# A change to a kernel

A Trainium2 kernel in Tile. Each change is traced through the code before it is run; then its result is given, and at the end why.

## The inputs

The reference program's inputs, by name, type and shape:

~~~text
x: float32 [2, 256, 256]
ctx_1024: float32 [2, 4096, 256]
mask_BxS2_bk0: bool [2, 4096]
mask_BxS2_ik0: int32 [2, 4096]
L0_xattn_Wq: float32 [256, 256]
L0_xattn_bq: float32 [256]
L0_xattn_Wk: float32 [256, 256]
L0_xattn_bk: float32 [256]
L0_xattn_Wv: float32 [256, 256]
L0_xattn_bv: float32 [256]
L0_xattn_Wo: float32 [256, 256]
L0_xattn_bo: float32 [256]
L0_attn_scale1: float32 [256]
L0_attn_scale2: float32 [256]
L0_attn_gamma: float32 [256]
L0_attn_qkv_w: float32 [768, 256]
L0_attn_proj_w: float32 [256, 256]
L0_attn_proj_b: float32 [256]
L0_attn_conv1_w: float32 [512, 256]
L0_attn_conv1_b: float32 [512]
L0_attn_conv2_w: float32 [256, 512]
L0_attn_conv2_b: float32 [256]
L0_ffn_w1_w: float32 [1024, 256]
L0_ffn_w1_s: float32 [1024]
L0_ffn_w2_w: float32 [1024, 256]
L0_ffn_w2_s: float32 [1024]
L0_ffn_h1_w: float32 [1024, 1024]
L0_ffn_h1_s: float32 [1024]
L0_ffn_h2_w: float32 [1024, 1024]
L0_ffn_h2_s: float32 [1024]
L0_ffn_w3_w: float32 [256, 1024]
L0_ffn_w3_s: float32 [256]
L1_xattn_Wq: float32 [256, 256]
L1_xattn_bq: float32 [256]
L1_xattn_Wk: float32 [256, 256]
L1_xattn_bk: float32 [256]
L1_xattn_Wv: float32 [256, 256]
L1_xattn_bv: float32 [256]
L1_attn_Wq: float32 [256, 256]
L1_attn_Wk: float32 [256, 256]
L1_attn_Wv: float32 [256, 256]
L1_attn_gamma: float32 [1]
L1_ffn_gate_w: float32 [8, 256]
L1_ffn_w_gate: float32 [8, 128, 256]
L1_ffn_w_up: float32 [8, 128, 256]
L1_ffn_w_down: float32 [8, 256, 128]
L2_xattn_Wq: float32 [256, 256]
L2_xattn_bq: float32 [256]
L2_xattn_Wk: float32 [256, 256]
L2_xattn_bk: float32 [256]
L2_xattn_Wv: float32 [256, 256]
L2_xattn_bv: float32 [256]
L2_attn_W_k: float32 [256, 256]
L2_attn_W_v: float32 [256, 256]
L2_attn_W_o: float32 [256, 256]
L2_ffn_router_w: float32 [256, 8]
L2_ffn_router_b: float32 [8]
L2_ffn_routed_w1: float32 [8, 256, 128]
L2_ffn_routed_w3: float32 [8, 256, 128]
L2_ffn_routed_w2: float32 [8, 128, 256]
L2_ffn_shared_w1: float32 [2, 256, 128]
L2_ffn_shared_w3: float32 [2, 256, 128]
L2_ffn_shared_w2: float32 [2, 128, 256]
L3_xattn_q_w: float32 [256, 256]
L3_xattn_q_b: float32 [256]
L3_xattn_k_w: float32 [256, 256]
L3_xattn_k_b: float32 [256]
L3_xattn_v_w: float32 [256, 256]
L3_xattn_v_b: float32 [256]
L3_attn_Wq: float32 [256, 256]
L3_attn_Wk: float32 [256, 256]
L3_attn_Wv: float32 [512, 256]
L3_attn_Wg: float32 [512, 256]
L3_attn_Wo: float32 [256, 512]
L3_attn_gnorm_w: float32 [128]
L3_ffn_wq: float32 [256, 256]
L3_ffn_bq: float32 [256]
L3_ffn_wk: float32 [256, 256]
L3_ffn_bk: float32 [256]
L3_ffn_wv: float32 [256, 256]
L3_ffn_bv: float32 [256]
L3_ffn_wo: float32 [256, 256]
L3_ffn_bo: float32 [256]
L3_ffn_ln1_g: float32 [256]
L3_ffn_ln1_b: float32 [256]
L3_ffn_ln2_g: float32 [256]
L3_ffn_ln2_b: float32 [256]
L3_ffn_wr: float32 [256, 8]
L3_ffn_w1: float32 [8, 256, 1024]
L3_ffn_b1: float32 [8, 1024]
L3_ffn_w2: float32 [8, 1024, 256]
L3_ffn_b2: float32 [8, 256]
~~~

## The kernel

This version passes the check below. Parts that the changes do not touch are left out, as marked.

~~~python
from contextlib import ExitStack, contextmanager
import numpy as np
import concourse.bacc as bacc
import concourse.bass as bass
import concourse.tile as tile
from concourse import mybir
from concourse.bass_utils import run_bass_kernel_spmd
F32 = mybir.dt.float32
F32R = mybir.dt.float32r
U8 = mybir.dt.uint8
I32 = mybir.dt.int32
AF = mybir.ActivationFunctionType
ALU = mybir.AluOpType
AX = mybir.AxisListType
PSUM = bass.MemoryType.PSUM
DRAM = bass.MemoryType.DRAM
P = 128
B, S, D, L = 2, 256, 256, 4096
# ... lines 19 to 28 left out
def half_swapped(w):
    return np.roll(w.reshape(4, 2, 32, -1), 1, axis=1).reshape(w.shape)
# ... lines 31 to 167 left out
    slot = np.broadcast_to(p.astype(np.float32), (P, P))
# ... lines 169 to 193 left out
    at, places = 0, {}
# ... lines 195 to 198 left out
COL_AT, NCOL = _places([(n, k) for n, k, _ in COLS])
ROW_AT, NROW = _places([(n, k) for n, k, _ in ROWS])
CONST_AT, NCONST = _places([(n, c.shape[1]) for n, c in _consts()])
def host_arrays(a):
    w = np.zeros((len(SLOTS), P, SLOT), np.float32)
    for i, parts in enumerate(SLOTS):
        at = 0
        for _, r, n, layout in parts:
# ... lines 207 to 213 left out
    return {
# ... lines 215 to 221 left out
        "rows": np.concatenate([a[key].reshape(-1) for _, _, key in ROWS])[None, :],
        "consts": np.ascontiguousarray(np.concatenate([c for _, c in _consts()], axis=1)),
    }
class Pair:
    def __init__(self, h, l, both=None):
        self.h, self.l, self.both = h, l, both
    def __getitem__(self, at):
        return Pair(self.h[at], self.l[at])
    def rearrange(self, *a, **k):
        return Pair(self.h.rearrange(*a, **k), self.l.rearrange(*a, **k))
# ... lines 232 to 234 left out
class Lane:
    def __init__(self, top, name, side):
        self.top, self.name, self.side = top, name, side
        self.tc, self.nc, self.ins = top.tc, top.nc, top.ins
        self.sm = top.ctx.enter_context(self.tc.tile_pool(name=f"{name}sm", bufs=2))
        self.n, self.flip = 0, 0
        self.mm_tags, self.mm_turn = ["mm"], 0
        self.score_tags, self.score_turn = [(self, "mm")], 0
        self.mm_from = None
    def t(self, pool, shape, tag, dt=F32, **k):
        self.n += 1
        return pool.tile(shape, dt, tag=tag, name=f"{self.name}{tag}_{self.n}", **k)
    def t2(self, pool, shape, tag, **k):
        both = self.t(pool, [shape[0], 2] + list(shape[1:]), tag, F32R, **k)
        return Pair(both[:, 0], both[:, 1], both)
    @contextmanager
    def pool(self, name, **k):
        with self.tc.tile_pool(name=f"{self.name}{name}", side=self.side, **k) as pool:
            yield pool
    def mm(self):
        if self.mm_from is not None:
            return self.mm_from()
        self.mm_turn = (self.mm_turn + 1) % len(self.mm_tags)
        return self.t(self.ps, [P, 512], self.mm_tags[self.mm_turn])
    def mm2(self):
        return self.mm().rearrange("p (a n) -> p a n", a=2)
    @staticmethod
    def slot(name):
        return next((i, s) for i, s in enumerate(SLOTS) if s[0][0] == name)
    def weights(self, *names, lo=None):
# ... lines 265 to 267 left out
        used = sum(r * n for _, r, n, _ in parts)
# ... lines 269 to 272 left out
        got, at = [], 0
        for _, r, n, _ in parts:
# ... lines 275 to 278 left out
    def weights_in(self, pool):
        self.wp, own = pool, self.wp
        yield
        self.wp = own
    def weights_plain(self, name, pool):
        i, ((_, r, n, _),) = self.slot(name)
# ... lines 285 to 288 left out
        at = COL_AT[name][0] + i
        return self.top.cols[:, at : at + n]
    def row(self, name, pool, tag=None):
        at, n = ROW_AT[name]
        r = self.t(pool, [P, n], tag or f"row_{name}", bufs=1)
        self.nc.sync.dma_start(r, self.ins["rows"][0:1, at : at + n].to_broadcast([P, n]))
        return r
    def const(self, pool, name):
        at, n = CONST_AT[name]
# ... lines 298 to 320 left out
    def mm3(self, out, a, b, start, stop, tie=lambda inst: None):
        for i, (x, y) in enumerate(((a.h, b.h), (a.h, b.l), (a.l, b.h))):
            tie(self.nc.tensor.matmul(out, lhsT=x, rhs=y, start=start and i == 0, stop=stop and i == 2))
# ... lines 324 to 348 left out
        ps = self.mm2()
# ... lines 350 to 371 left out
        ps = self.mm2()
# ... lines 373 to 377 left out
        ps = self.mm2()
# ... lines 379 to 384 left out
        ps = self.proj_t(w, xT, 0)
# ... lines 386 to 394 left out
    def add_rows(self, x, row, pool, tag="xb"):
        xb = self.t(pool, [P, 2, D], tag, bufs=1)
        self.nc.gpsimd.tensor_tensor(xb, x, self.pair(row), ALU.add)
        return xb
    def dram(self, shape, name):
        return self.t(self.top.dram, shape, name)
    ADD = 3 * HD
    def to_dram(self, pair, dst):
        self.nc.sync.dma_start(dst.rearrange("r m p n -> p r m n"), pair.both.bitcast(F32))
    def rows_from(self, x, at, n, src, step=1):
        to = x[at : at + step * (n - 1) + 1 : step].bitcast(F32)
        self.nc.sync.dma_start(to, src.bitcast(F32) if src.dtype == F32R else src)
    def stack(self, x, src, heads, parts, at=0, step=1):
# ... lines 408 to 414 left out
        for at, k in ones:
# ... lines 416 to 418 left out
    def shift_rows(self, mp, nm, qs, step=1):
        nc, n = self.nc, nm.shape[2]
        both = self.t(self.sm, [P, 2, 2, n], f"sh_both{n}", F32R)
        nc.vector.tensor_copy(both[:, :, 0, :], nm)
        nc.vector.tensor_sub(both[:, :, 1, :], nm, both[:, :, 0, :].bitcast(F32))
        both = both.bitcast(F32)
        def rest(tie=lambda inst: None):
            ps = self.mm()
            for t in range(2):
                tie(nc.tensor.transpose(ps[: 2 * n, t * P : (t + 1) * P], both[:, t, :, :].rearrange("p a j -> p (a j)"), self.top.eye))
# ... lines 429 to 433 left out
    def mh_scores(self, mp, keys, queries, scale, tie=lambda inst: None):
        nc = self.nc
        p = self.t(mp, [P, GRP, S], "p", bufs=self.p_bufs)
        for a in range(0, GRP, 2):
            ps = self.score()
            for j in range(2):
                tie(nc.tensor.matmul(ps[:, j, :], lhsT=keys(a + j), rhs=queries(a + j), start=True, stop=True))
            self.last_exp = nc.scalar.activation(p[:, a : a + 2, :], ps, AF.Exp, scale=scale)
        return p
    def mh_values(self, p, v, acc, start, stop, after=None, tie=lambda inst: None):
        for j in range(GRP):
            inst = self.nc.tensor.matmul(acc[STRIP * j : STRIP * j + v(j).shape[1], :S], lhsT=v(j), rhs=p[:, j, :], start=start, stop=stop)
            tie(inst)
# ... lines 447 to 449 left out
    def score(self):
        self.score_turn = (self.score_turn + 1) % len(self.score_tags)
        lane, tag = self.score_tags[self.score_turn]
        return lane.t(lane.ps, [P, 512], tag).rearrange("p (a n) -> p a n", a=2)
    def mh_finish(self, g, acc, o, full=True):
# ... lines 455 to 462 left out
        def rest(tie=lambda inst: None):
            ps = self.mm()
            for t in range(2):
                tie(nc.tensor.transpose(ps[:, t * P : (t + 1) * P], oT[:, t * P : (t + 1) * P], self.top.eye))
# ... lines 467 to 489 left out
class Perceiver:
    def __init__(self, ctx, tc, ins, out):
        self.ctx, self.tc, self.nc, self.ins, self.out = ctx, tc, tc.nc, ins, out
        pool = lambda name, **k: ctx.enter_context(tc.tile_pool(name=name, **k))
# ... lines 494 to 504 left out
    CK = 256
    def x_queries(self, n, x):
        k, nc = self.a, self.nc
        pre, scale = f"x{n}", (1.0 / 16.0, 1.0, 4.0)[n]
        wq, wk = k.weights(f"{pre}.wq", f"{pre}.wk")
        qkT = self.x.t2(self.xq, [P, 2, S], "qkT", bufs=2)
        qb, fill = (self.x.t(self.x.sm, [P, 2], tag) for tag in ("qb", "fill"))
        with k.pool("xq", bufs=1) as ap:
            xnT = k.transposed(k.layernorm(x, ap), ap, "xnT")
            qf = k.t(ap, [P, 2, S], "qf")
            ps = k.proj_t(wq, xnT, 0)
            for m in range(2):
                nc.scalar.activation(qf[:, m, :], ps[:, m, :], AF.Identity, bias=k.col(f"{pre}.bq", m))
            qT = k.t2(ap, [P, 2, S], "qT")
            k.split(qT, qf)
            k.split(qkT, k.proj_t(wk, qT, 0), scale=scale)
            psb = k.mm()
            for i in range(2):
                for c in range(2):
                    nc.tensor.matmul(psb[:, i : i + 1], lhsT=qf[:, c, i * P : (i + 1) * P], rhs=k.col(f"{pre}.bk", c), start=c == 0, stop=c == 1)
            nc.vector.tensor_scalar(qb, psb[:, :2], scale, None, ALU.mult)
            if n == 0:
                nc.vector.tensor_scalar(fill, qb, -1.0, -1.0e9, ALU.mult, ALU.add)
        return qkT, qb, fill
    def xattn_mean(self, xp, n, b, queries):
# ... lines 530 to 537 left out
        tie = Turns(self.tc).put
        raw, kx, vx, gone, score, exps, turned = {}, {}, {}, {}, {}, {}, {}
        least, most, total, o = ([None, None] for _ in range(4))
# ... lines 541 to 555 left out
        def parts(name, got, u):
            got[u] = []
            for h, r in enumerate(raw.pop((name, u))):
                both = k.t(xp, [P, 2, 2, self.CK], name, F32R, bufs=self.KV_BUFS[name])
                x = Pair(both[:, 0], both[:, 1])
# ... lines 561 to 566 left out
        def scores(i):
# ... lines 568 to 581 left out
            for h in range(n_h):
                for c in range(2):
                    k.mm3(score[i][:, h * self.CK : (h + 1) * self.CK], qkT[:, c, q * P : (q + 1) * P], kx[u][h][:, c, :], c == 0, c == 1, tie)
            if q == 1 and u in prep:
                self.prep(xp, b, u, kx[u], *w3)
        def greatest(i):
            u, q = divmod(i, 2)
            if masked:
                tie(nc.vector.copy_predicated(score[i], gone[u], fill[:, q : q + 1].to_broadcast([P, self.UN])))
            nm = k.t(k.sm, [P, 1], f"nm{q}")
            tie(nc.vector.tensor_reduce(nm, score[i], axis=AX.X, op=ALU.max, negate=True))
            if u:
                tie(nc.vector.tensor_scalar(nm, nm, least[q], None, ALU.min))
            least[q] = nm
        def exponents(i):
            u, q = divmod(i, 2)
            p, su = k.t(xp, [P, self.UN], "p", bufs=2), k.t(k.sm, [P, 1], f"su{q}", bufs=4)
            tie(nc.scalar.activation(p, score.pop(i), AF.Exp, bias=least[q], accum_out=su))
            top, down = k.t(k.sm, [P, 1], f"top{q}"), None
            tie(nc.vector.tensor_scalar(top, least[q], -1.0, qb[:, q : q + 1], ALU.mult, ALU.add))
            if u:
                down = k.t(k.sm, [P, 1], f"down{q}")
                tie(nc.scalar.activation(down, top, AF.Exp, bias=most[q], scale=-1.0))
            most[q], exps[i] = top, (p, su, down)
        def turn(i):
            p, pst = exps[i][0], k.t(k.ps, [P, 512], "mm")
            for t in range(n_t):
                tie(nc.tensor.transpose(pst[:, t * P : (t + 1) * P], p[:, t * P : (t + 1) * P], self.eye))
            turned[i] = k.t2(xp, [P, self.UN], "pT", bufs=2)
            tie(nc.scalar.copy(turned[i].h, pst))
            return lambda: tie(nc.vector.tensor_sub(turned[i].l, pst, turned[i].h))
        def values(i):
            u, q = divmod(i, 2)
            (_, su, down), pT = exps.pop(i), turned.pop(i)
            acc = k.t(k.ps, [P, 512], "mm")[:, :D]
            for t in range(n_t):
                k.mm3(acc, pT[:, t * P : (t + 1) * P], vx[u][t // 2][:, t % 2, :], t == 0, t == n_t - 1, tie)
            if u == 0:
                o[q], total[q] = k.t(xp, [P, D], f"o{q}", bufs=1), su
                tie(nc.vector.tensor_copy(o[q], acc))
            else:
                tie(nc.vector.tensor_scalar(su, total[q], down, su, ALU.mult, ALU.add))
                tie(nc.vector.scalar_tensor_tensor(o[q], o[q], down, acc, ALU.mult, ALU.add))
                total[q] = su
        steps = 2 * n_u
        for i in range(steps + 2):
            rest = lambda: None
            if i < steps:
                scores(i)
            if 1 <= i <= steps:
                rest = turn(i - 1)
            if i < steps:
                greatest(i)
            rest()
            if i < steps:
# ... lines 637 to 639 left out
        ps = k.mm2()
# ... lines 641 to 649 left out
    def xattn(self, xp, n, b, x, queries):
# ... lines 651 to 654 left out
        if n == 0:
            wv, wo = k.weights("x0.wv", "x0.wo")
            xb = k.add_rows(x, k.row("x0.bo", xp, "bias"), xp, "xn")
            oT = k.proj_t_split(wv, oT, xp, "kvk", bias="x0.bv", bufs=2)
            w = wo
        else:
            (w,) = k.weights(f"{pre}.wv")
            xb = k.add_rows(x, k.row(f"{pre}.bv", xp, "bias"), xp, "xn")
        nc.vector.tensor_add(y, k.proj(w, oT), xb)
        return y
    def prep_alone(self, xp, b, units, bufs=None):
# ... lines 666 to 670 left out
        for u in units:
            kx = []
            for h in range(self.UN // self.CK):
                at = b * L + u * self.UN + h * self.CK
                both = k.t(xp, [P, 2, 2, self.CK], "kx", F32R, bufs=bufs or self.KV_BUFS["kx"])
                kx.append(Pair(both[:, 0], both[:, 1]))
# ... lines 677 to 679 left out
            k.mm_tags = ["mm", "mm", "pr"]
            self.prep(xp, b, u, kx, *w3, bufs=1 if bufs else 2)
            k.mm_tags = ["pr"]
    def prep(self, xp, b, u, kx, wk, wv, bufs=2):
        k, nc = self.x, self.nc
        for m in range(2):
            ps = k.mm()
# ... lines 687 to 715 left out
    def l0_attn(self, k, b, x, wp=None):
# ... lines 717 to 722 left out
        with k.pool("a0", bufs=1) as ap:
# ... lines 724 to 728 left out
            xb = k.add_rows(xn, bp, ap)
# ... lines 730 to 736 left out
            for i in range(2):
                ps = k.mm()
# ... lines 739 to 755 left out
            for i in range(2):
                ps = k.mm()
# ... lines 758 to 773 left out
            nc.vector.tensor_add(y, u, xb)
# ... lines 775 to 829 left out
    def tanh_half(self, g, ps, m=None):
# ... lines 831 to 837 left out
    def l1_attn(self, b, x):
        k, nc = self.a, self.nc
        wq, wk = k.weights("a1.wq", "a1.wk")
        (wv,) = k.weights("a1.wv")
        with k.pool("a1", bufs=1) as ap:
            gamma = k.row("a1.gamma", ap)
            xn = k.layernorm(x, ap)
            xnT = k.transposed(xn, ap, "xnT")
            fT = k.proj_t_split(wq, xnT, ap, "fT")
            gT = k.proj_t_split(wk, xnT, ap, "gT")
            h = k.t2(ap, [P, 2, D], "h")
            k.split(h, k.proj(wv, xnT))
            base = k.t(ap, [P, 2, D], "base")
            nc.gpsimd.tensor_tensor(base, x, xn, ALU.add)
            out = self.new_x(b)
            ps = k.proj([fT[:, c, :] for c in range(2)], gT)
            nm = k.t(k.sm, [P, 2], "nm2")
            nc.vector.tensor_reduce(nm, ps, axis=AX.X, op=ALU.max, negate=True)
            p = k.t(ap, [P, 2, S], "p")
            su = k.t(k.sm, [P, 2], "su2")
            for t in range(2):
                nc.scalar.activation(p[:, t, :], ps[:, t, :], AF.Exp, bias=nm[:, t : t + 1], accum_out=su[:, t : t + 1])
            ri = k.t(k.sm, [P, 2], "ri2")
            nc.vector.reciprocal(ri, su)
            pT = k.transposed(p, ap, "pT")
            pso = k.proj([h[:, s, :] for s in range(2)], pT)
            u = k.t(ap, [P, 2, D], "u")
            for t in range(2):
                nc.vector.tensor_scalar(u[:, t, :], pso[:, t, :], ri[:, t : t + 1], gamma, ALU.mult, ALU.mult)
            nc.gpsimd.tensor_tensor(out, u, base, ALU.add)
        return out
    def logits(self, k, xnT, gate, bias=None, out=None):
        w = k.col(gate, 0, 16).rearrange("p (c e) -> p c e", c=2)
        ps = k.mm()[:, :16].rearrange("p (t e) -> p t e", t=2)
# ... lines 872 to 881 left out
    def wide(v):
        return v.unsqueeze(2).to_broadcast([P, v.shape[1], 8])
    def first_max(self, v, tag, hot=None):
        k, nc, nt = self.a, self.nc, v.shape[1]
        mx = k.t(k.sm, [P, nt], f"fm{nt}_{tag}")
        nc.vector.reduce_max(mx, v, axis=AX.X)
        at = k.t(k.sm, [P, nt, 8], f"fm{nt}_at")
        nc.vector.tensor_tensor(at, v, self.wide(mx), ALU.is_equal)
        nc.vector.tensor_mul(at, at, self.first.unsqueeze(1).to_broadcast([P, nt, 8]))
        most = k.t(k.sm, [P, nt], f"fm{nt}_most")
        nc.vector.reduce_max(most, at, axis=AX.X)
        if hot is None:
            hot = k.t(k.sm, [P, nt, 8], f"fm{nt}_hot_{tag}")
        nc.vector.tensor_tensor(hot, at, self.wide(most), ALU.is_equal)
# ... lines 896 to 901 left out
    def along(self, fp, g):
        k, nc = self.a, self.nc
        ps = k.mm()
# ... lines 905 to 923 left out
            nc.vector.scalar_tensor_tensor(u, psu, 0.5, g, ALU.mult, ALU.mult)
        else:
            nc.gpsimd.tensor_tensor(g, g, gate, ALU.mult)
            nc.vector.tensor_mul(u, psu, g)
        k.split(h, u)
    def experts_weights(self, g, u, d):
        k = self.a
        wg, wu = [None, None], [None, None]
        for i in range(2):
            (wg[i],) = k.weights(f"{g}.{i}")
            (wu[i],) = k.weights(f"{u}.{i}")
        return wg, wu, lambda: k.weights(f"{d}.0")[0] + k.weights(f"{d}.1")[0]
    def l1_ffn(self, b, x):
        k, nc = self.a, self.nc
        wg, wu, wd = self.experts_weights("f1.wg", "f1.wu", "f1.wd")
        with k.pool("f1", bufs=2) as fp:
            xn = k.layernorm(x, fp)
            xf = k.t(fp, [P, 2, S], "xf", bufs=1)
            k.copy(xf, k.transpose2(xn, 0))
            top, hot = self.first_max(self.logits(k, xf, "f1.gate"), "a")
            gates = self.along(fp, hot)
            rw = k.t(k.sm, [P, 2], "rw")
            nc.scalar.activation(rw, top, AF.Tanh, scale=0.5)
            nc.vector.tensor_scalar(rw, rw, 0.5, 0.5, ALU.mult, ALU.add)
            xs = k.t(fp, [P, 2, D], "xs", bufs=1)
            for i in range(2):
                nc.vector.tensor_scalar(xs[:, i, :], xn[:, i, :], rw[:, i : i + 1], None, ALU.mult)
            xsT = k.transposed(xs, fp, "xsT")
            h = k.t2(fp, [P, 8, S], "h", bufs=1)
            for e in range(0, 8, 2):
                self.glu(fp, h[:, e : e + 2, :], wg[e // 4], wu[e // 4], xsT, e % 4, gates[:, e : e + 2, :])
# ... lines 955 to 962 stand in the diff
            xnT = k.transposed(k.layernorm(x, ap), ap, "xnT")
            sel = k.const(ap, "sq").rearrange("p (m h) -> p m h", m=2)
            diag = k.const(ap, "diag")
            k.mh_tiles(ap)
            ks = [k.stack_tile(ap, f"k{i}", S, [(k.ADD, 2)]) for i in range(2)]
            qs = [k.stack_tile(ap, f"q{i}", S, [(k.ADD + 2, 2)]) for i in range(2)]
            qT = k.t2(ap, [P, 2, S], "qT")
            sq = k.t(ap, [P, 2, S], "o")
            ps = k.proj_t(wk, xnT, 0)
            nc.scalar.activation(sq, ps, AF.Square)
            k.split(qT, ps)
            q_d = k.dram([2, 2, P, S], f"a2q{b}")
            k.to_dram(qT, q_d)
            ps = k.mm()
            for m in range(2):
                nc.tensor.matmul(ps[:HEADS, :S], lhsT=sel[:, m, :], rhs=sq[:, m, :], start=m == 0, stop=m == 1)
            sqs = k.t2(ap, [HEADS, S], "sqs")
            k.split(sqs, ps[:HEADS, :S])
            sqd = k.dram([2, HEADS, S], f"a2s{b}")
            for i, part in enumerate((sqs.h, sqs.l)):
                nc.sync.dma_start(sqd[i], part.bitcast(F32))
            v = k.t(ap, [P, 2, HEADS, STRIP], "v")
            nc.gpsimd.memset(v, 0.0)
            nc.gpsimd.memset(v[:, :, :, HD], 1.0)
            k.copy(v[:, :, :, :HD], k.proj(wk, xnT).rearrange("p t (h d) -> p t h d", d=HD))
            bd = k.t(ap, [P, 2, P], "bd")
            ps = k.mm2()
            for c in range(2):
                for d in range(2):
                    k.mm3(ps[:, c, :], wk[d][:, c * P : (c + 1) * P], wv[d], d == 0, d == 1)
            for c in range(2):
# ... lines 994 to 997 left out
            for g in range(4):
                k4, q4 = ks[g % 2], qs[g % 2]
                g4 = slice(GRP * g, GRP * g + GRP)
                k.stack(k4, q_d, g4, k.KEYS)
                k.stack(q4, q_d, g4, k.QUERIES)
                k.rows_from(q4, k.ADD, 2, sqd[:, g4, :])
                k.rows_from(k4, k.ADD + 2, 2, sqd[:, g4, :])
                acc = k.mm()
                ps = [k.mh_scores(ap, lambda j: k4[:, j, t * P : (t + 1) * P], lambda j: q4[:, j, :], 0.5) for t in range(2)]
# ... lines 1007 to 1018 left out
    def l2_ffn(self, b, x):
        k, nc = self.a, self.nc
        s1, s3 = k.weights("f2.s1", "f2.s3")
        (s2,) = k.weights("f2.s2")
        w1, w3, w2 = self.experts_weights("f2.w1", "f2.w3", "f2.w2")
        with k.pool("f2", bufs=2) as fp:
            br = k.row("f2.br", fp)
            xf = k.t(fp, [P, 2, S], "xf", bufs=1)
            xnT = k.transposed(k.layernorm(x, fp), fp, "xnT", plain=xf)
            lg = self.logits(k, xf, "f2.gate", bias=br)
            v1, hot1 = self.first_max(lg, "a")
            v2, hot2 = self.first_max(self.without(lg, hot1), "b")
            d = k.t(k.sm, [P, 2], "gd")
            nc.vector.tensor_sub(d, v2, v1)
            nc.scalar.activation(d, d, AF.Exp)
            g1 = k.t(k.sm, [P, 2], "g1")
            nc.vector.tensor_scalar(g1, d, 1.0, None, ALU.add)
            nc.vector.reciprocal(g1, g1)
            g2 = k.t(k.sm, [P, 2], "g2")
            nc.vector.tensor_mul(g2, d, g1)
            g8 = k.t(k.sm, [P, 2, 8], "g8")
            nc.vector.tensor_mul(g8, hot1, self.wide(g1))
            h2 = k.t(k.sm, [P, 2, 8], "gh")
            nc.vector.tensor_mul(h2, hot2, self.wide(g2))
            nc.vector.tensor_add(g8, g8, h2)
            gates = self.along(fp, g8)
            h = k.t2(fp, [P, 10, S], "h", bufs=1)
            self.glu(fp, h[:, 0:2, :], s1, s3, xnT, 0)
            for e in range(0, 8, 2):
                self.glu(fp, h[:, 2 + e : 4 + e, :], w1[e // 4], w3[e // 4], xnT, e % 4, gates[:, e : e + 2, :])
            out = self.new_x(b)
            nc.vector.tensor_add(out, k.proj([s2[0], s2[1]] + w2(), h), x)
        return out
    N_C = L // 1024
    HALF = 64
    PARTS = 4
    MASK, SHIFT = 3, 7
# ... lines 1056 to 1065 stand in the diff
        def tile(tag, n):
            return k.t(self.early if at < self.N_C else self.late, [P, GRP, n], tag, F32R, bufs=1)
        if c == 0 and i < self.Q_SETS:
            x = tile(f"q{i}", S)
            nc.gpsimd.tensor_copy(x, self.unmask.unsqueeze(1).to_broadcast([P, GRP, S]))
            self.x3_q.append(x)
        if at < self.RING:
            x = tile(f"k{at}", 512)
            nc.gpsimd.memset(x.bitcast(F32), 1.0)
            self.x3_k.append(x)
        return self.x3_q[i % self.Q_SETS], self.x3_k[at % self.RING]
    def gone_keys(self):
        k, nc = self.a, self.nc
        d = k.t(self.dram, [B, L], "gone_d", U8)
        g = k.t(self.fix, [B * L // P, P], "gone", U8)
        nc.sync.dma_start(g, self.ins["keep"].rearrange("b (k p) -> (b k) p", p=P))
        nc.vector.tensor_scalar(g, g, 0.0, None, ALU.is_equal)
        nc.sync.dma_start(d.rearrange("b (k p) -> (b k) p", p=P), g)
        return d
    def masks(self):
        k, nc = self.a, self.nc
        with k.pool("mask", bufs=1) as mp:
            mi = k.t(mp, [B * L // P, P], "mi", I32)
            nc.sync.dma_start(mi, self.ins["drop"].rearrange("b (k p) -> (b k) p", p=P))
            mf = k.t(mp, [B * L // P, P], "mf")
            nc.vector.tensor_scalar(mf, mi, 0.0, -BIG, ALU.is_gt, ALU.mult)
            nc.sync.dma_start(self.md.rearrange("b (k p) -> (b k) p", p=P), mf)
            for b in range(B):
                src = self.md[b : b + 1, :].rearrange("a (u n) -> (a u) n", n=512).unsqueeze(1).to_broadcast([L // 512, GRP, 512])
                nc.sync.dma_start(self.mk_d[b], src)
            fill = k.t(mp, [4, 2048], "fill")
            nc.gpsimd.memset(fill, 1.0)
            nc.sync.dma_start(self.fill_d, fill)
    def x3_queries(self, b, x):
        k = self.a
        (wq,) = k.weights("x3.wq")
        with k.pool("x3q", bufs=1) as ap:
            xnT = k.transposed(k.layernorm(x, ap), ap, "xnT")
            k.to_dram(k.proj_t_split(wq, xnT, ap, "qT", bias="x3.bq"), self.q_d[b])
    def l3_xattn(self, xs):
        k, nc = self.x, self.nc
        n_c = self.N_C
        n = B * GRP * n_c
        state, out, full, later = {}, {}, [], []
        tie, step, steps = lambda inst: None, 1, iter(())
        def place(at):
# ... lines 1112 to 1118 stand in the diff
            if c == 0:
                for h in range(2):
                    at = h * self.HALF
                    for r, part in enumerate(k.QUERIES):
                        src = self.q_d[b, part].rearrange("m (h d) n -> d (m h) n", d=HD)
                        k.rows_from(q4, at + r, HD, src[:, g4, :], self.PARTS)
                    if i >= self.Q_SETS:
                        k.rows_from(q4, at + self.SHIFT, 2, self.zeros, self.PARTS)
                state[i] = q4, k.t(self.early, [P, 2, GRP, 2 * n_c], "pm", bufs=2), []
            q4, pm, ks = state[i]
            u2 = slice(2 * c, 2 * c + 2)
            for r, src in ((0, self.kh_d), (1, self.kh_d), (2, self.kl_d)):
                nc.sync.dma_start(k4[r :: self.PARTS].bitcast(F32), src[b, u2, :, g4, :].rearrange("u d j n -> (u d) j n"))
            nc.sync.dma_start(k4[self.MASK :: self.HALF].bitcast(F32), self.mk_d[b, u2])
# ... lines 1133 to 1152 stand in the diff
                nc.vector.tensor_reduce(nm, pm, axis=AX.X, op=ALU.max, negate=True)
                rest = k.shift_rows(self.early, nm, [(q4, h * self.HALF + self.SHIFT) for h in range(2)], self.PARTS)
                later.append([self.LATER, lambda: rest(tie)])
            yield
        def exponents(at, s, values):
            _, _, c, i = place(at)
            q4, _, ks = state[i]
            p = k.t(xp, [P, 2, GRP, S], "p", bufs=k.p_bufs)
            for a in range(0, GRP, 2):
                advance()
                ps = [k.score() for _ in range(2)]
                for j in range(2):
                    for h in range(2):
                        rows = slice(h * self.HALF, (h + 1) * self.HALF)
                        tie(nc.tensor.matmul(ps[h][:, j, :], lhsT=ks[c][rows, a + j, s * P : (s + 1) * P], rhs=q4[rows, a + j, :], start=True, stop=True))
                exps = [nc.scalar.activation(p[:, h, a : a + 2, :], ps[h], AF.Exp, scale=0.25) for h in range(2)]
                if values:
                    finish(*values.pop(0))
            return [(p[:, h], at, s, h, exps[h]) for h in range(2)]
        def finish(p, at, s, h, after):
            b, g, c, i = place(at)
            if s + h == 0:
                v = k.t(xp, [P, 2, 4, GRP, HD + 1], "v", bufs=3)
                nc.sync.dma_start(v.rearrange("p u k j r -> p (u k j r)"), self.v_d[b, g, :, 2 * c : 2 * c + 2].rearrange("p u n -> p (u n)"))
                state["v"] = v
            v, end = state["v"], c == n_c - 1 and s == 3 and h == 1
            k.mh_values(p, lambda j: v[:, h, s, j, :], acc, c + s + h == 0, end, after, tie)
            if end:
                if g == 0:
                    out[b] = self.new_x(b)
                rest = k.mh_finish(g, acc, out[b])
                later.append([self.LATER, lambda: finished(rest, b, g)])
        def finished(rest, b, g):
            rest(tie)
            at = slice(64 * g, 64 * g + 64)
            o = out[b][:, :, at]
            nc.gpsimd.tensor_tensor(o, o, xs[b][:, :, at], ALU.add)
            nc.gpsimd.tensor_tensor(o, o, k.pair(bv[:, at]), ALU.add)
            if g == GRP - 1:
                full.append((b, out[b]))
        def advance(n=1):
            for _ in range(n):
                next(steps, None)
                for x in later[:]:
                    x[0] -= 1
                    if not x[0]:
                        later.remove(x)
                        x[1]()
# ... lines 1201 to 1230 stand in the diff
                if full:
                    yield full.pop()
            advance(self.STEPS - 8)
        for x in last:
# ... lines 1235 to 1246 stand in the diff
            self.tc.add_manual_dep(inst.ins, self.tied.ins.name, order, reason="in turn")
        self.tied = inst
    @staticmethod
    def a3_weights(k):
        w = k.weights("a3.wq", "a3.wqs") + k.weights("a3.wk", "a3.wks")
        return w + k.weights("a3.wv") + k.weights("a3.wg")
    def l3_attn(self, k, b, x, w=None):
        nc = self.nc
        wq, wqs, wk, wks, wv, wg, *wo = w or self.a3_weights(k)
        with k.pool("a3", bufs=1) as ap:
            xnT = k.transposed(k.layernorm(x, ap), ap, "xnT")
            cos, sin = k.const(ap, "cos"), k.const(ap, "sin")
            decay = k.const(ap, "decay").rearrange("p (t h n) -> p t h n", t=2, h=4)
            gn = k.row("a3.gn", ap)
            rot = []
            for i, (w, s) in enumerate(((wq, wqs), (wk, wks))):
                r = k.t(ap, [P, 2, S], f"rot{i}")
                u = k.t(ap, [P, 2, S], "u")
                nc.vector.tensor_mul(u, k.proj_t(w, xnT, 0), k.pair(cos))
                v = k.t(ap, [P, 2, S], "w")
                nc.vector.tensor_mul(v, k.proj_t(s, xnT, 0), k.pair(sin))
                nc.gpsimd.tensor_tensor(r, u, v, ALU.add)
                rot.append(r)
            qT, kT = rot
            v = k.t(ap, [P, 2, 512], "v")
            gg = k.t(ap, [P, 2, 512], "gg")
            for i in range(2):
                for w, dst in ((wv, v), (wg, gg)):
                    ps = k.mm()
                    for c in range(2):
                        k.mm3(ps, xnT[:, c, i * P : (i + 1) * P], w[c], c == 0, c == 1)
# ... lines 1278 to 1296 left out
            for t in range(2):
                ps = k.mm().rearrange("p (h n) -> p h n", h=4)
# ... lines 1299 to 1304 left out
                nc.vector.reduce_sum(ss, sq, axis=AX.X)
# ... lines 1306 to 1329 left out
        for at in (2, 9, 10, 17, 19):
# ... lines 1331 to 1349 left out
    def l3_ffn_attn(self, k, b, x, w, rows, tiles, picks, out):
        nc = self.nc
        wq, wk, wv, wo = w
        with k.pool("f3a", bufs=1) as ap:
            xn, hn = k.layernorm(x, ap, second=("hn", 1 + 1e-5, 1e-10))
            qs, ks, v = tiles
            bv, bo, g2, c2 = rows
# ... lines 1357 to 1364 left out
            def products(at, rows, left, right):
                both = k.t(k.ps, [P, 1024], "f").rearrange("p (h a n) -> p h a n", h=2, a=2)
                for a in range(2):
                    for h in range(2):
                        r = slice(h * self.HALF, h * self.HALF + rows)
                        nc.tensor.matmul(both[:, h, a, :], lhsT=left(r, at + a), rhs=right(r, at + a), start=True, stop=True)
                return both
            for at in range(0, HEADS // 2, 4):
                nm = k.t(k.sm, [P, 2, 2, 4], "sh_nm8")
                for t in range(2):
                    for a in range(0, 4, 2):
                        both = products(at + a, k.ADD, lambda r, j: qs[r, j, t * P : (t + 1) * P], lambda r, j: ks[r, j, :])
                        nc.vector.tensor_reduce(nm[:, t, :, a : a + 2], both, axis=AX.X, op=ALU.max, negate=True)
# ... lines 1378 to 1380 left out
                ps = k.mm()
# ... lines 1382 to 1387 left out
            for g in range(HEADS // GRP):
                acc, ps = k.mm(), []
                for t in range(2):
                    both = products(2 * g, k.ADD + 2, lambda r, j: ks[r, j, t * P : (t + 1) * P], lambda r, j: qs[r, j, :])
                    p = k.t(ap, [P, 2, 2, S], "p", bufs=k.p_bufs)
                    nc.scalar.activation(p.rearrange("p a h n -> p h a n"), both, AF.Exp, scale=0.25)
# ... lines 1394 to 1397 left out
            xb = k.add_rows(xn, bo, ap, "hn")
            oT = k.transposed(o, ap, "hT")
            y = k.t(ap, [P, 2, D], "hTs")
            nc.vector.tensor_add(y, k.proj(wo, oT), xb)
# ... lines 1402 to 1412 left out
    def route(self, lg, tri, ones, pool):
# ... lines 1414 to 1416 left out
        mx, _ = self.first_max(lg, "a", m[:, :, 0, :])
        self.first_max(self.without(lg, m[:, :, 0, :]), "b", m[:, :, 1, :])
        mf = k.t(pool, [P, 8], "r_mf")
        nc.vector.reduce_sum(mf, m[:, :, 0, :].rearrange("p t e -> p e t"), axis=AX.X)
        n = k.mm()[:, : NT * 16].rearrange("p (t i e) -> p t i e", t=NT, i=2)
# ... lines 1422 to 1431 left out
        pr = sm("r_pr", 8)
        nc.vector.tensor_sub(pr, lg, self.wide(mx))
        nc.scalar.activation(pr, pr, AF.Exp)
        su = sm("r_su")
        nc.vector.reduce_sum(su, pr, axis=AX.X)
        nc.vector.reciprocal(su, su)
        nc.vector.tensor_mul(pr, pr, self.wide(su))
        pk = sm("r_pk", 2, 8)
        nc.vector.tensor_mul(pk, kept, pr.unsqueeze(2).to_broadcast([P, NT, 2, 8]))
        w = sm("r_w", 2)
        nc.vector.reduce_sum(w, pk, axis=AX.X)
        den = sm("r_den")
        nc.vector.reduce_sum(den, w, axis=AX.X)
# ... lines 1445 to 1452 left out
    def moe(self, h2, lg, out, base, consts, pool):
        k, nc, cap = self.a, self.nc, P
        tri, ones, slot = consts
# ... lines 1456 to 1459 left out
        ps = [[k.mm() for _ in range(2)] for _ in range(2)]
# ... lines 1461 to 1479 left out
        acc = [k.t(k.ps, [P, 512], "acc").rearrange("p (t d) -> p t d", t=2) for _ in range(2)]
        for e in range(8):
# ... lines 1482 to 1484 left out
            for half in range(2):
                ps = k.mm().rearrange("p (f s) -> p f s", f=4)
# ... lines 1487 to 1494 left out
            psg = k.mm()
# ... lines 1496 to 1500 left out
            ps = k.mm()
# ... lines 1502 to 1514 left out
            nc.sync.dma_start(self.out.rearrange("(t p) d -> p t d", p=P)[:, at, :], out[:, at, :])
    PREP = {(1, 0): range(6, 8), (1, 1): range(4, 8), (2, 1): range(0, 4)}
    ALONE = {}
    FIRST, BEFORE, BEHIND = (0, 2), (2, 4), (4, 6)
    KV_BUFS = {"kx": 4, "vx": 4, "raw": 6}
    POOL = {"kx": (0, 1), "vx": (1, 1)}
    @contextmanager
    def psum(self, lane, **tags):
        with self.tc.tile_pool(name=f"{lane.name}ps{lane.n}", bufs=1, space=PSUM, side=lane.side) as pool:
            lane.ps = PoolTags(pool, tags)
            yield
    def run(self):
        nc, a, x = self.nc, self.a, self.x
        self.eye = a.const(self.fix, "eye")
        xb = [self.new_x(b) for b in range(B)]
        for b in range(B):
            nc.sync.dma_start(xb[b], self.ins["x"][b * S : (b + 1) * S, :].rearrange("(t p) d -> p t d", p=P))
        self.cols = a.t(self.fix, [P, NCOL], "cols")
        nc.sync.dma_start(self.cols, self.ins["cols"])
        self.first = a.const(self.fix, "first")
        self.unmask = a.const(self.fix, "unmask").to_broadcast([P, S])
        self.mhalf = a.t(self.fix, [P, 4], "mhalf")
        nc.gpsimd.memset(self.mhalf, -0.5)
        self.w1h, self.w12 = a.t(self.fix, [P, 8], "w1h"), a.t(self.fix, [P, 8], "w12")
        nc.vector.tensor_scalar(self.w1h, a.col("f0.w1", 0, 8), 0.5, None, ALU.mult)
        nc.vector.tensor_mul(self.w12, self.w1h, a.col("f0.w2", 0, 8))
        self.q_d = a.dram([B, 2, 2, P, S], "q_d")
        self.gone_d = self.gone_keys()
        self.kh_d = a.dram([B, L // 512, HD, HEADS, 512], "kh_d")
        self.kl_d = a.dram([B, L // 512, HD, HEADS, 512], "kl_d")
        self.mk_d = a.dram([B, L // 512, GRP, 512], "mk_d")
# ... lines 1546 to 1559 stand in the diff
            a.wraw = wa.enter_context(a.pool("wraw", bufs=2))
            a.wp = wa.enter_context(a.pool("w", bufs=4))
            with ExitStack() as early:
                x.mm_tags = ["pr"]
                self.x3_q, self.x3_k = [], []
                l3 = self.l3_xattn(xb)
                with self.psum(x, mm=2, s=2, pr=1), self.psum(a, mm=3), x.pool("wraw", bufs=1) as x.wraw, x.pool("w", bufs=2) as wp, x.pool("xq", bufs=1) as self.xq:
                    x.wp = wp
                    with x.pool("x", bufs=1) as xp:
                        xq = {0: self.x_queries(0, xb[0])}
                        self.prep_alone(xp, 0, range(*self.FIRST))
                        xb[0] = self.xattn(xp, 0, 0, xb[0], xq[0])
                        xq[1] = self.x_queries(0, xb[1])
                        xb[0] = self.l0_attn(a, 0, xb[0])
                        xb[1] = self.xattn(xp, 0, 1, xb[1], xq[1])
                    with x.pool("x0", bufs=1) as xp, a.pool("f0", bufs=2) as fp:
                        self.prep_alone(xp, 0, range(*self.BEFORE), 2)
                        with x.pool("w0", bufs=2) as w0:
                            x.mm_tags = ["s"]
                            xb[1] = self.l0_attn(x, 1, xb[1], w0)
                        x.mm_tags = ["pr"]
                        xb[0] = self.l0_ffn(0, xb[0], fp)
                        xq[0] = self.x_queries(1, xb[0])
                        self.prep_alone(xp, 0, range(*self.BEHIND), 2)
                    with x.pool("x", bufs=1) as xp:
                        with a.pool("f0", bufs=2) as fp:
                            xb[1] = self.l0_ffn(1, xb[1], fp)
                        xq[1] = self.x_queries(1, xb[1])
                        xb[0] = self.xattn(xp, 1, 0, xb[0], xq[0])
# ... lines 1589 to 1603 stand in the diff
                        if y is None:
                            af(2, b)
                        else:
                            xb[b] = y
            x.mm_from = None
            fp = self.ctx.enter_context(x.pool("f3", bufs=1))
            base, h2 = x.t(fp, [P, NT, D], "base"), x.t2(fp, [P, NT, D], "h2")
            lg = x.t(fp, [P, NT, 8], "lg")
            consts = x.const(fp, "tri"), x.t(fp, [P, P], "ones"), x.const(fp, "slot")
            nc.gpsimd.memset(consts[1], 1.0)
            with self.psum(a, mm=2, f=1), self.psum(x, mm=2, f=1), x.pool("w", bufs=1) as x.wp:
                rows = [a.row(f"f3.{r}", x.wp) for r in ("bv", "bo", "g2", "c2")]
                picks = self.picks(a, x.wp), a.const(x.wp, "extra")
                x.mm_tags, x.score_tags, x.wraw, x.p_bufs = ["mm"], [(x, "mm")], a.wraw, 2
                w = self.a3_weights(a) + x.weights("a3.wo")
                lanes = a, x
                for b, k in enumerate(lanes):
                    xb[b] = self.l3_attn(k, b, xb[b], w)
                w = a.weights("f3.wq", "f3.wk") + a.weights("f3.wv", "f3.wo")
                for b, k in enumerate(lanes):
                    with k.pool("f3t", bufs=1) as tp:
                        at = slice(2 * b, 2 * b + 2)
                        self.l3_ffn_attn(k, b, xb[b], w, rows, self.f3_tiles(k, tp), picks, (base[:, at, :], h2[:, at, :], lg[:, at, :]))
        with self.psum(a, mm=6, acc=2), a.pool("wraw", bufs=4) as a.wraw, a.pool("w", bufs=7) as a.wp, a.pool("f3m", bufs=1) as pool:
            self.moe(h2, lg, a.t(pool, [P, NT, D], "out"), base, consts, pool)
class PoolTags:
    def __init__(self, pool, bufs):
        self.pool, self.bufs = pool, bufs
    def tile(self, shape, dt, tag, name):
        return self.pool.tile(shape, dt, tag=tag, name=name, bufs=self.bufs[tag])
def kernel(**inputs):
# ... lines 1635 to 1642 left out
~~~

## The check

Each version is built for the chip and then run in the instruction-level simulator with its race detector on. The run must end, and the outputs must be finite and agree with the reference within bounds. A version can fail by a data race, a semaphore race, a deadlock, NaN or inf, wrong values, a read of memory that it has not written, or a refusal by the build. The simulator fills memory that was never written with NaN and refuses most reads of bytes that still belong to an earlier tile. Tile gives a tile its slot at its first write; tiles of one tag take their slots in the order in which the code first writes them, while other ready work may be reordered; a deadlock over slots is found when the kernel is built. The race detector takes semaphore waits and drains, with what follows from them, as order. Queue order serves between TensorE's matmuls and transposes, except in the row-tile case below; on another engine it does not order a compute instruction's write after an earlier compute instruction's read, whatever the distance. It also counts as data races, when nothing orders them, two engines on one PSUM bank and 32-partition quadrant, reads included; two matmuls from different row tiles of one tiling mode into one bank and quadrant; and two Pool instructions in which different Q7 cores both read or both write the same 16 partitions, the cores being counted from each operand's start partition. A wait on an engine's compute instruction covers its earlier compute instructions. Most reads of SBUF or PSUM bytes last written under another tensor's name are refused, padding included.

## Change 1, to the kernel above

~~~diff
--- before.py
+++ after.py
@@ -955,8 +955,8 @@
             out = self.new_x(b)
             nc.vector.tensor_add(out, k.proj(wd(), h), x)
         return out
-    def l2_attn(self, b, x):
-        k, nc = self.a, self.nc
+    def l2_attn(self, k, b, x):
+        nc = self.nc
         wk, wv = k.weights("a2.wk", "a2.wv")
         (wo,) = k.weights("a2.wo")
         with k.pool("a2", bufs=1) as ap:
@@ -1056,10 +1056,8 @@
     RING = 7
     Q_SETS = 3
     LEAD = 1
-    WIDE = 4
     STEPS = 9
     LATER = 4
-    EARLY = 3
     def x3_tiles(self, at):
         k, nc = self.x, self.nc
         i, c = divmod(at, self.N_C)
@@ -1112,7 +1110,7 @@
             i, c = divmod(at, n_c)
             b, g = divmod(i, GRP)
             return b, g, c, i
-        def max_steps(at, early=False):
+        def max_steps(at):
             b, g, c, i = place(at)
             g4 = slice(GRP * g, GRP * g + GRP)
             q4, k4 = self.x3_tiles(at)
@@ -1133,20 +1131,12 @@
             ks.append(k4)
             for j in range(GRP):
                 for t in range(2):
-                    if early:
-                        ps = [self.a.mm() for _ in range(2)]
-                    else:
-                        both = self.x3_find()
-                        ps = [both[:, :512], both[:, 512:]]
+                    both = self.x3_find()
                     for h in range(2):
                         rows = slice(h * self.HALF, (h + 1) * self.HALF)
-                        tie(nc.tensor.matmul(ps[h], lhsT=q4[rows, j, t * P : (t + 1) * P], rhs=k4[rows, j, :], start=True, stop=True))
+                        tie(nc.tensor.matmul(both[:, h * 512 : (h + 1) * 512], lhsT=q4[rows, j, t * P : (t + 1) * P], rhs=k4[rows, j, :], start=True, stop=True))
                     at = pm[:, t, j, 2 * c : 2 * c + 2]
-                    if early:
-                        for h in range(2):
-                            nc.vector.reduce_max(at[:, h : h + 1], ps[h], axis=AX.X)
-                    else:
-                        nc.vector.tensor_reduce(at, both.rearrange("p (h n) -> p h n", h=2), axis=AX.X, op=ALU.max)
+                    nc.vector.tensor_reduce(at, both.rearrange("p (h n) -> p h n", h=2), axis=AX.X, op=ALU.max)
                     yield
             if c == n_c - 1:
                 nm = k.t(k.sm, [P, 2, GRP], "sh_nm")
@@ -1201,30 +1191,22 @@
         ahead = n_c + self.LEAD
         self.zeros = k.t(self.early, [2 * GRP, S], "zeros", F32R, bufs=1)
         nc.gpsimd.memset(self.zeros.bitcast(F32), 0.0)
-        for at in range(self.EARLY):
-            steps = max_steps(at, early=True)
-            advance(self.STEPS)
-        yield None
         xp = self.late
         self.x3_banks(k)
         bv = k.row("x3.bv", xp)
         k.mh_tiles(xp)
         acc = k.t(self.a.ps, [P, 512], "acc")
         nc.vector.memset(acc, 0.0)
-        for at in range(self.EARLY, n_c):
+        yield 1, None
+        for at in range(ahead):
             steps = max_steps(at)
             advance(self.STEPS)
-        advance(self.LATER)
-        yield 1, None
-        for at in range(n_c, ahead):
-            steps = max_steps(at)
-            advance(self.STEPS)
+            if at == n_c - 1:
+                advance(self.LATER)
         last = []
         self.tied = None
         tie = self.tie
         for at in range(n):
-            if at == self.WIDE:
-                self.x3_banks(k, wide=True)
             steps = max_steps(at + ahead) if at + ahead < n else iter(())
             for s in range(4):
                 last = exponents(at, s, last)
@@ -1235,12 +1217,11 @@
             finish(*x)
         advance(self.LATER)
         yield full.pop()
-    def x3_banks(self, k, wide=False):
-        self.x3_psum.close()
-        self.x3_psum.enter_context(self.psum(k, f=2, s=1) if wide else self.psum(k, f=1, s=3))
+    def x3_banks(self, k):
+        self.x3_psum.enter_context(self.psum(k, f=2, s=1))
         self.x3_find = lambda: k.t(k.ps, [P, 1024], "f")
         k.mm_from = lambda: self.x3_find()[:, :512]
-        k.score_tags = [(k, "s")] + 2 * [(self.a if wide else k, "mm" if wide else "s")]
+        k.score_tags = [(k, "s")] + 2 * [(self.a, "mm")]
     def tie(self, inst):
         if self.tied is not None:
             order = mybir.DependencyInfo(mybir.DependencyClass.NoSync, mybir.DependencyReason.DATA)
@@ -1546,14 +1527,13 @@
         self.v_d = a.dram([B, 4, P, L // 512, 4 * GRP * (HD + 1)], "v_d")
         self.md = a.dram([B, L], "md")
         self.fill_d = a.dram([4, 2048], "fill_d")
-        blocks = (), (self.l1_attn, self.l1_ffn), (self.l2_attn, self.l2_ffn)
         def af(n, b):
-            for stage in blocks[n]:
-                xb[b] = stage(b, xb[b])
-            if n == 2:
+            if n == 1:
+                xb[b] = self.l1_ffn(b, self.l1_attn(b, xb[b]))
+                xq[b] = self.x_queries(2, xb[b])
+            else:
+                xb[b] = self.l2_ffn(b, xb[b])
                 self.x3_queries(b, xb[b])
-            else:
-                xq[b] = self.x_queries(n + 1, xb[b])
         a.p_bufs = 2
         x.p_bufs, x.score_tags = 4, [(x, "s")]
         with ExitStack() as wa:
@@ -1589,15 +1569,18 @@
                         for n in range(1, 3):
                             if n == 1:
                                 self.masks()
+                            else:
+                                xb[0] = self.l2_attn(a, 0, xb[0])
                             af(n, 0)
                             if n == 2:
                                 self.early = early.enter_context(a.pool("x3e", bufs=2))
-                                next(l3)
                             xb[1] = self.xattn(xp, n, 1, xb[1], xq[1])
                             self.prep_alone(xp, *self.ALONE.get((n, 1), (0, ())))
                             if n < 2:
                                 af(n, 1)
                                 xb[0] = self.xattn(xp, n + 1, 0, xb[0], xq[0])
+                    x.mm_tags = ["mm", "mm", "pr"]
+                    xb[1] = self.l2_attn(x, 1, xb[1])
                 x.p_bufs = 3
                 with ExitStack() as self.x3_psum, self.psum(a, mm=2, acc=1), x.pool("x3", bufs=2) as self.late:
                     for b, y in l3:
~~~

### Trace

1. Diff in order.
   - `l2_attn` takes its lane `k`. This moves its weights, pool "a2", `sm` tags, `mm()` and `score()` banks.
   - `WIDE` and `EARLY` go.
   - `max_steps` loses `early` and always writes one [P,1024] "f" tile, reduced by one `tensor_reduce`.
   - The generator sets up `zeros`, banks, `bv`, `mh_tiles` and `acc`, yields `(1, None)`, then runs `at` 0..4.
   - The pool switch at `WIDE` goes, and `x3_banks` is always f=2, s=1 with scores on (x,"s"), (a,"mm"), (a,"mm").
   - `af` drops `l2_attn`. It is called on `a` for b=0, and on `x` with `mm_tags = ["mm","mm","pr"]` for b=1, before the lane's PSUM closes.
   - `next(l3)` goes.

2. Does the generator still deliver what its consumer unpacks? `for b, y in l3` meets `(1, None)` first, so `af(2, 1)` runs `l2_ffn` and `x3_queries`. The old bare `yield None` would not unpack, and it is gone together with `next(l3)`. Later yields are pairs from `full`. `xs` is the list `xb` itself, so the residual `xs[b]` is read after both updates. That closes.

3. Are the block sequences kept?
   - b=0: `xattn(2,0)` ends iteration n=1. Iteration n=2 then runs `l2_attn(a,0)`, and `af(2,0)` does the ffn and `x3_queries(0)`.
   - b=1: `af(1,1)` gives `xq[1]`, then come `xattn(2,1)`, `l2_attn(x,1)` and, in the l3 loop, `l2_ffn` and `x3_queries(1)`.
   - `af(n,b)` is called only with n 1 or 2, so the else branch is n=2. `xq` entries for layer 2 are made in n=1 for both b. No stage is lost or doubled.

4. PSUM while `l2_attn(x,1)` runs. Lane x holds mm=2, s=2, pr=1 and lane a mm=3, which is 8 banks. The call stands at the indentation of `with x.pool("x")`, inside `self.psum(x, ...)`, so `x.ps` is live and all three tags exist in `PoolTags`. `mm_turn` is taken modulo 3, so it is safe whatever its old value.

5. Can slots deadlock there? In group g, `acc = k.mm()` takes one of mm/mm/pr. The scores use "s" with two banks: each trip of `mh_scores` fills one and Exp releases it, so score slots never wait on `acc`. If `acc` is in "pr", the next "pr" request is three `mm()` calls later. The visible calls between are the one for the transposes in `rest` and, before the last group, the next group's `acc`. `mh_finish` for this group is in left-out lines, and its printed `rest` takes only one bank. Earlier in the function each `ps` is consumed before the next one is filled. `sq` and `split(qT, ps)` both read the same `ps`, then `ps` is rebound. Two "p" tiles are held per group against `x.p_bufs` = 4. No cycle is visible.

6. Weights on lane x: `x.wp` has bufs=2. `a2.wk` and `a2.wv` are requested as one slot and `a2.wo` as another. The prep weights have no later reader, since preparation ended with pool "x". Two live slots fit two buffers. The left-out body of `weights` is the same method for both lanes.

7. Does the new pool fit? Pool "x" is closed when x's "a2" opens, and the side keeps one raw buffer, two weight slots and "xq". Before, b=1's "a2" stood beside the "x3" pool. That pool's k tiles are 3 × 8 KiB, its q tiles 2 × 4 KiB, and its p tiles 3 × 8 KiB: 56 KiB before v. The growth is two more p tiles of 4 KiB each. `xq` is 2 × 4 KiB. The full total cannot be formed, but the exchange is towards more room.

8. Pool order: `x3e` is entered on a's side in n=2 after `af(2,0)` as before, and `early` outlives the inner `with`. The a-side SBUF stack above it holds nothing when `x3e` opens, and x's "a2" is on the other side. The nesting holds.

9. l3 PSUM: a holds mm=2 and acc=1, x holds f=2 tiles of 4 KiB (4 banks) and s=1. That is 2+1+4+1 = 8 banks. The pool is opened once and is closed by `x3_psum` after `late` and `psum(a)`. `self.early` and `self.late` are both assigned before the first `next`, and `self.a.ps` is already the mm/acc pool when `acc` is made.

10. Max pass, at=0: `x3_tiles(0)` gives q0 and k0 from early. `q_d[0]` was written by `x3_queries(0)`, and `mk_d` by `masks` in n=1. `kh_d` for b=0 came from units 0–8 (FIRST, BEFORE, BEHIND, then PREP (1,0)). For h=0 and 1 the matmuls use rows 0–63 and 64–127 and write columns 0–511 and 512–1023, so the two row tiles are in two different banks. The PSUM page of the Trainium skill makes one bank and quadrant from two row tiles the hazard. When the f tile is reused, bank h gets the same row tile again after a vector read. `rest` in `shift_rows` may put a full-height transpose in the first half, but its reader stands between. That closes.

11. The reduction `both.rearrange("p (h n) -> p h n", h=2)` is [P,2,512] to `at` [P,2], a single PSUM input into SBUF. This is the form that chunks 3 onward used already. It fills `pm[..., 2c:2c+2]` for c=0..3, so 8 columns are written before the `negate` reduction reads them.

12. Prefill count: each generator has 8 loop yields plus a last one, and STEPS is 9. At at=3 the ninth step appends `[4, rest]` and lowers it to 3, and `advance(LATER)` fires it on the third call. Then at=4 runs. ahead = 4+1 = 5, so the main loop begins with `max_steps(5)`. Chunks 0..n-1 each appear once. `tie` is still the no-op in prefill and is rebound before `exponents`, so `rest(tie)` works both times.

13. Main loop, at=0..3 now wide: could the a.mm score banks meet a stale user? `l2_ffn(1)` and `x3_queries(1)` fill a.mm earlier in the code, and each such tile has a reader. `exponents` cycles s, mm, mm, two per trip. A bank that passes from h=0 to h=1 changes row tile, and the Exp of its former tile separates the writes. A middle trip (at=16, b=1) needs `q_d[1]`, stored at the first yield. The last trips find `steps` empty through `iter(())`. The f slots for `mh_finish`'s rest are freed by vector reads already issued.

14. Shared names: DRAM tags `a2q{b}` and `a2s{b}` differ by b. `x.mh_tiles` is set for "a2" and set again for l3 in `xp` before use. `x.mm_from` is still None during `l2_attn(x,1)`, since `x3_banks` runs only at the generator's first step.

15. Weighing: no certain fault was met. The riskiest new access is `l2_attn(x,1)` holding `acc` in the rotating mm/mm/pr banks. It closes on `score_tags = [(x, "s")]` and on `rest` taking one bank. Remaining doubt lies in left-out lines 1007–1018 and in the SBUF space. The forecast is a pass.

Verdict before the run: it passes the check (chance of passing: 85 in 100).

### Result

The version passed the check. It also gave the right result on a Trainium2 chip.

## Why change 1 passed

A near version deadlocked:

~~~text
DeadlockException: Deadlock detected!
Tile xv_1758_12472 (needed by I-12473, InstDMACopy from kernel.py::1167) is waiting for a slot of tag 'v' of pool 'xx3' (bufs=3); all of that tag's slots are held by xv_1690_12035, xv_1716_12175, xv_1734_12313.
Tile xs_1682_12003 (needed by I-12005, InstMatmult from kernel.py::1158) is waiting for a slot of tag 's' of pool 'xps1620' (bufs=1); all of that tag's slots are held by xs_1681_12002.
Tile awr_1145_16983 (needed by I-16984, InstDMACopy from kernel.py::270) is waiting for a slot of tag 'wr' of pool 'awraw' (bufs=2); all of that tag's slots are held by awr_1143_16978, xwr_2294_16505.
[cut]
~~~

From that version to this one:

~~~diff
--- before.py
+++ after.py
@@ -1057,5 +1057,4 @@
     Q_SETS = 3
     LEAD = 1
-    BOTH = 1
     STEPS = 9
     LATER = 4
@@ -1209,6 +1208,4 @@
         tie = self.tie
         for at in range(n):
-            if at == self.BOTH:
-                k.score_tags += 2 * [(self.a, "mm")]
             steps = max_steps(at + ahead) if at + ahead < n else iter(())
             for s in range(4):
@@ -1225,5 +1222,5 @@
         self.x3_find = lambda: k.t(k.ps, [P, 1024], "f")
         k.mm_from = lambda: self.x3_find()[:, :512]
-        k.score_tags = [(k, "s")]
+        k.score_tags = [(k, "s")] + 2 * [(self.a, "mm")]
     def tie(self, inst):
         if self.tied is not None:
~~~

The tightest place is `exponents`. It makes `ps = [k.score() for _ in range(2)]`, fills both tiles in turn (j outer, h inner), and only afterwards writes the two `AF.Exp` readers. Two score slots must therefore be open at once, but `x3_banks` gives lane x only `s=1`. What keeps it right is `k.score_tags = [(k, "s")] + 2 * [(self.a, "mm")]`: consecutive requests fall on s+mm, mm+s or mm+mm, and `self.psum(a, mm=2, acc=1)` supplies two mm slots.

The near version had `[(k, "s")]` alone until `at == self.BOTH`, that is through the whole of at=0. Its message says `xs_1682_12003`, needed by matmul I-12005, waits for tag 's' (bufs=1), held by `xs_1681_12002`. These are likely `ps[1]` and `ps[0]` of one trip. `ps[0]` is freed by its Exp, which needs the j=1, h=0 matmul. `tie` places that matmul after the j=0, h=1 one, which needs `ps[1]`: a cycle. The `v` and `wr` waits are likely knock-on, since the tied work that should free their slots stands behind it. The rule comes from the code and the message: tiles filled together before any is read need as many slots where a manual order interleaves their fills, as `tie` does here. The old kernel was protected for at=0 to 3 by `f=1, s=3`.

The trace in hindsight. The forecast was right. Step 13 came nearest: it printed the s, mm, mm cycle but asked only about stale users and row tiles, not whether two open tiles fit `s=1`. Step 15 then named `l2_attn(x,1)` as the riskiest place, so the decisive risk was not tested. Step 10 is false in "units 0–8": FIRST, BEFORE, BEHIND and PREP (1, 0) give units 0 to 7, eight in all. Step 6 rests on the left-out body of `weights`, step 5 on left-out parts of `mh_finish`, and step 14 on the unprinted `mh_tiles`. The pass settles the doubts over lines 1007–1018 and SBUF space for this build; the chip run gave the right result too.

To carry over. When a change moves a rotating list of PSUM tags or the point where it is widened, count for the first trip how many tiles are filled before the first reader, and compare that with the slots the list reaches, especially where a manual order ties the fills.
